# A change to a kernel

A Trainium2 kernel in raw Bass. Each change is traced through the code before it is run; then its result is given, and at the end why.

## The inputs

From the reference program:

~~~python
kernel_name = 'mk_conv_preact_d2_conv_nhwc128_r4_c935c3'
~~~

The reference program's inputs, by name, type and shape:

~~~text
x: float32 [16, 32, 32, 32]
L0_conv_ln_w: float32 [32]
L0_conv_ln_b: float32 [32]
L0_conv_Wq: float32 [32, 128]
L0_conv_Wk: float32 [32, 128]
L0_conv_Wv: float32 [32, 128]
L0_conv_Wg: float32 [32, 128]
L0_conv_bg: float32 [128]
L0_conv_Wo: float32 [128, 32]
L0_conv_bo: float32 [32]
L1_conv_alpha_in: float32 [1]
L1_conv_beta_in: float32 [1]
L1_conv_W_la: float32 [32, 32]
L1_conv_b_la: float32 [32]
L1_conv_W_ga: float32 [32, 32]
L1_conv_b_ga: float32 [32]
L1_conv_W_lb: float32 [32, 32]
L1_conv_b_lb: float32 [32]
L1_conv_W_gb: float32 [32, 32]
L1_conv_b_gb: float32 [32]
L1_conv_alpha_o: float32 [1]
L1_conv_beta_o: float32 [1]
L1_conv_W_go: float32 [32, 32]
L1_conv_b_go: float32 [32]
L1_conv_W_lo: float32 [32, 32]
L1_conv_b_lo: float32 [32]
~~~

## The kernel

This version passes the check below. Parts that the changes do not touch are left out, as marked.

~~~python
import concourse.bass as bass
from concourse import mybir
from contextlib import ExitStack
f32 = mybir.dt.float32
f16 = mybir.dt.float16
bf16 = mybir.dt.bfloat16
ACT = mybir.ActivationFunctionType
ALU = mybir.AluOpType
AX = mybir.AxisListType
N, L, D, H, C = 16, 32, 32, 8, 16
A2, A4 = 4, 8
SB = 4
NS = L // SB
QS = SB * A4
COLS = QS * N
HP = H // 2
EPS = 1e-5
HI, LO = 0, 1
def build(nc, x, ln_w, ln_b, Wq, Wk, Wv, Wg, bg, Wo, bo, al_in, be_in, W_la, b_la, W_ga, b_ga,
          W_lb, b_lb, W_gb, b_gb, al_o, be_o, W_go, b_go, W_lo, b_lo, out):
    ctx = ExitStack()
    with ctx:
        def sb(name, shape, dt=f32):
            return ctx.enter_context(nc.sbuf_tensor(name, shape, dt))
        sem_names = {}
        def sem(name):
            s = ctx.enter_context(nc.semaphore(name))
            sem_names[name] = s
            return s
# ... lines 30 to 37 left out
        Z = sb("Z", [128, 2, A4, 2, A2, D, SB], f16)
        t_sb = sb("t_sb", [128, 2, QS, H, N], f16)
        S_sb = sb("S_sb", [128, QS, A2, N])
        PP = sb("PP", [128, 2, QS, 128], f16)
        P2 = PP[:, 0].rearrange("p q (k m) -> p q k m", k=2)
        PT = PP[:, 1]
# ... lines 44 to 48 left out
        nmax = sb("nmax", [128, 2, 32])
        ident = sb("ident", [128, 128])
        ident16 = sb("ident16", [128, 128], f16)
        seqsum = sb("seqsum", [128, 128])
# ... lines 53 to 95 left out
        ones_bf = sb("ones_bf", [128, 128], bf16)
        ones_col = sb("ones_col", [128, 1])
        col = sb("col", [128, 17])
        g2 = sb("g2", [128, 12, N])
        ksum = sb("ksum", [128, 2, 8])
        ksum2 = sb("ksum2", [128, 2])
        (Bgo, Blo, Ain, Bin, Aout, Bout, V, RV, KR, KS, KT, CV, T0, BGH, RW, BOH, BLH) = range(17)
        gn_sq = th[:, :, :, :].rearrange("p k h c -> p (k h c)").rearrange("p (e m) -> p e m", e=A2)
        gn_x = [S_sb[:, 16 * k:16 * k + 16].rearrange("p q a n -> p (q a n)") for k in (0, 1)]
        z1 = [t_sb[:, k].rearrange("p q h i -> p (q h i)").rearrange("p (a n b) -> p a n b", a=A4, n=N)
              for k in (HI, LO)]
        z1f = [v.rearrange("p (f n b) -> p f n b", f=A4, n=4)
               for v in (zc[:, :, :, :, :].rearrange("p k a b d -> p (k a b d)"), sq[:, :])]
        a_buf = [u_sb[:, 2 * k:2 * k + 2].rearrange("p h q i -> p (h q i)")
                 .rearrange("p (c i) -> p c i", c=D) for k in (0, 1)]
        b_buf = [u_sb[:, 4 + 2 * k:6 + 2 * k].rearrange("p h q i -> p (h q i)")
                 .rearrange("p (c i) -> p c i", c=D) for k in (0, 1)]
        x_perm = u_sb[:, :, :, :].rearrange("p h q i -> p (h q i)").rearrange("p (b e d) -> p b e d", b=L, e=A2)
        bbd = [PP[:, :, :, :].rearrange("p k q m -> p (k q m)").bitcast(f32)
               .rearrange("p (n c j) -> p n c j", n=4, j=L), x_tok[:, :, :, :].rearrange("p a b c -> p (a b c)").rearrange("p (n c j) -> p n c j", n=4, j=L)]
        gt = [S_sb[:, 4 * k:4 * k + 4].rearrange("p q a n -> p (q a n)")
              .rearrange("p (m c a) -> p m (c a)", a=A2, m=2) for k in range(3)]
        x1_nfb = xT[:, :].rearrange("p (b f n) -> p b n f", f=A4, n=N)
        k_sb = og[:, :, :].rearrange("p h c -> p (h c)")
        kT = th[:, :, :, :].rearrange("p k h c -> p (k h c)")
        tg = Z[:, :, :, :, :, :, :].rearrange("p r f k e d b -> p (r f k e d b)").bitcast(f32)
        x2 = tg[:, 4096:8192]
        tg = tg[:, 0:4096]
        pair_n = lambda v, u: v[:, :, 2 * u:2 * u + 2]
        unit4 = lambda v, u: pair_n(v.rearrange("p (b n f) -> p b n f", n=N, f=A4), u)
        unit = lambda v, u: unit4(v, u).rearrange("p b n f -> p b (n f)")
        unit_ps = lambda bank: bank[:, :].rearrange("p (f n b) -> p b n f", f=A4, n=2)
        kT_u = lambda u: kT.rearrange("p (f m) -> p f m", f=A4)[:, :, 64 * u:64 * u + 64]
        z1_u = lambda p, u: z1[p][:, :, 2 * u:2 * u + 2].rearrange("p f n b -> p f (n b)")
        bank_lo = lambda u: PS[(7, 0, 3, 4, 5, 6, 7, 0)[UNITS.index(u)]]
        out_tok = u_sb[:, :, :, :].rearrange("p h q i -> p (h q i)").rearrange("p (a b d) -> p a b d", a=A2, b=L)
        zn_dram = nc.dram_tensor("zn_dram", [N, A4, NS, 2, A2, D * SB], f16, kind="Internal").ap()
        k_dram = nc.dram_tensor("k_dram", [D, A4, A2, N * L], f32, kind="Internal").ap()
        PS = [ctx.enter_context(nc.psum_tensor(f"PS{i}", [128, 512], f32)) for i in range(8)]
        bank_tg = lambda i: PS[i % 3]
        bank_s = lambda i: PS[3 + i % 2]
        bank_b = lambda i: PS[5 + i % 2]
        bank_u = lambda i: PS[(5, 3, 4, 6)[i % 4]]
        bank_o = lambda e: PS[3 + e]
        bank_w = PS[7]
        x_in = [sem(f"x_in{i}") for i in range(A2)]
        wts_in = sem("wts_in")
        wts2_in = sem("wts2_in")
        zeros_w = sem("zeros_w")
# ... lines 145 to 185 left out
        pt_mm = sem("pt_mm")
        pt_ok = [sem("pt_ok0"), sem("pt_ok1")]
        u_mm = sem("u_mm")
        u_ok = sem("u_ok")
        o_mm = sem("o_mm")
        o_ok = sem("o_ok")
        w_mm = sem("w_mm")
        x1_ok = sem("x1_ok")
        x1_sq = sem("x1_sq")
        x1_st = sem("x1_st")
        g2_ok = sem("g2_ok")
        g2_mm = sem("g2_mm")
        bbd_z = sem("bbd_z")
        z1_m = [sem("z1_m0"), sem("z1_m1")]
        z1_h = sem("z1_h")
        z1_l = [sem("z1_l0"), sem("z1_l1")]
        pj_mm = sem("pj_mm")
        pj_th = sem("pj_th")
        pj_ok = sem("pj_ok")
        bbd_ld = [sem("bbd_ld0"), sem("bbd_ld1")]
        k_mm = sem("k_mm")
        k_cp = sem("k_cp")
        k_sq = sem("k_sq")
        k_st = [sem("k_st0"), sem("k_st1")]
        kT_ld = [sem(f"kT_ld{g}") for g in range(4)]
        go_mm = sem("go_mm")
        go_th = sem("go_th")
        k_ok = sem("k_ok")
        ks_mm = sem("ks_mm")
        lo_mm = sem("lo_mm")
        lo_s = sem("lo_s")
        lo_g = sem("lo_g")
        x2_ok = [sem("x2_ok0"), sem("x2_ok1")]
        x2_mm = sem("x2_mm")
        x2_cp = [sem("x2_cp0"), sem("x2_cp1")]
        out_st = sem("out_st")
        LZ, LV = 7, 4
        LOOPS = (NS - 4) // 2
        UNITS = (0, 2, 4, 1, 3, 5, 6, 7)
        POOL_UNITS = (0, 2, 1, 3)
        NZ_MASKS, NZ_Z = 15, 3
        WTS, WTS2 = 16 * 9, 16 * 16
        def bcast(ap, axis, n):
            v = ap.unsqueeze(axis)
            return v.to_broadcast([n if i == axis else s for i, s in enumerate(v.shape)])
        edb = lambda z: z.rearrange("p e b d -> p e d b")
        def wait_zn(engine, j):
            if j == 0:
                engine.wait_ge(ln_0, LZ)
            else:
                engine.wait_ge(ln_z, LZ * j)
        block = ctx.enter_context(nc.Block())
        x_src = x.rearrange("n (f e) b c -> (n f) e (b c)", e=A2)
        out_dst = out.rearrange("n (f e) b c -> (n f) e (b c)", e=A2)
        def sp_store(sp, j, par):
            wait_zn(sp, j)
            sp.dma_start(zn_dram.rearrange("n f s k e m -> (n f) s (k e m)")[:, bass.ds(j, 1)],
                         zn_tok[:, par].rearrange("p k e d b -> p (k e d b)").unsqueeze(1)).then_inc(zn_st[par], 16)
        def sp_period(sp, j, par, half, last=False):
            sp.wait_ge(zT_ok, j + 1)
            if j == 1:
                sp.wait_ge(s_mm, 4)
            for e in range(A2):
                rows = slice(D * e, D * e + D)
                sp.dma_start(zbd[rows, e], znT[rows]).then_inc(zbd_ld, 16)
            if not last:
                sp_store(sp, j + 1, 1 - par)
            else:
                sp.wait_ge(u_mm, 8 * (j - 1))
            sp.wait_ge(zn_st[par], 16 * (half + 1))
            for copy in range(2):
                for e in range(A2):
                    r0 = 64 * copy + N * e
                    sp.dma_start(Z[r0:r0 + N, par, :, :, e].rearrange("p f k d b -> p f k (d b)"),
                                 zn_dram[:, :, bass.ds(j, 1), :, e].rearrange("n f s k m -> n (f s) k m")
                                 ).then_inc(Z_ld[par], 16)
        def k_store(engine, g):
            engine.wait_ge(k_cp, 2 * g + 2)
            src = k_sb.rearrange("p (s c m) -> p s c m", s=2, c=8)[:, g % 2]
            dst = k_dram[:, :, :, 128 * g:128 * g + 128]
            engine.dma_start(dst.rearrange("(c8 c4) f e m -> c4 (f e) c8 m", c4=4)
                             .rearrange("c4 i c8 m -> (c4 i) c8 m"), src).then_inc(k_st[g % 2], 16)
        def k_load(engine, g):
            engine.wait_ge(k_st[g % 2], 16 * (g // 2 + 1))
            for e in range(A2):
                engine.dma_start(kT.rearrange("p (f m) -> p f m", f=A4)[D * e:D * e + D, :, 128 * g:128 * g + 128],
                                 k_dram[:, :, e, 128 * g:128 * g + 128]).then_inc(kT_ld[g], 16)
        @block.sync
        def _(sp):
# ... lines 275 to 299 left out
            sp_store(sp, 0, 0)
            for j in range(3):
                sp_period(sp, j, j % 2, j // 2)
            for it in range(LOOPS):
                for i in range(2):
                    sp_period(sp, 2 * it + 3 + i, 1 - i, it + 1 + i)
            sp_period(sp, NS - 1, 1, NS // 2 - 1, last=True)
            def bbd_load(g):
                sp.wait_ge(pj_ok, 16 * (g + 1))
                if g == 0:
                    sp.wait_ge(bbd_z, 2)
                if g >= 2:
                    sp.wait_ge(k_mm, 2 * (g - 1))
                for n in range(4):
                    rows = slice(L * n, L * n + L)
                    sp.dma_start(bbd[g % 2][rows, n].rearrange("p c j -> p (c j)"),
                                 b_buf[g % 2][rows].rearrange("p c j -> p (c j)")).then_inc(bbd_ld[g % 2], 16)
            bbd_load(0)
            bbd_load(1)
            k_store(sp, 0)
            k_load(sp, 0)
            bbd_load(2)
            k_store(sp, 1)
            k_load(sp, 1)
            bbd_load(3)
            k_store(sp, 2)
            k_load(sp, 2)
            k_store(sp, 3)
            k_load(sp, 3)
            for i in range(0, NS, 2):
                for m in (i, i + 1):
                    sp.wait_ge(x2_cp[m % 2], m // 2 + 1)
                sp.dma_start(out_dst[:, :, SB * D * i:SB * D * (i + 2)],
                             out_tok[:, :, SB * i:SB * (i + 2)].rearrange("p e b d -> p e (b d)")).then_inc(out_st, 16)
            sp.wait_ge(out_st, 16 * (NS // 2))
        def pool_ln_front(pool, j, par):
            z = zc[:, par].rearrange("p e b d -> p e (b d)").rearrange("p e (b d) -> p e b d", d=D)
            if j >= 2:
                wait_zn(pool, j - 2)
            nc.gpsimd.tensor_tensor(z, x_tok[:, :, bass.ds(j * SB, SB), :],
                                    bcast(bcast(gn_r[:, :], 1, SB), 1, A2), ALU.mult).then_inc(ln_z, 1)
            pool.wait_ge(ln_z, LZ * (j - 1) + 1)
            zf = zc[:, par].rearrange("p e b d -> p (e b) d")
            nc.gpsimd.tensor_tensor(zf, zf, bcast(gn_sh[:, :], 1, A2 * SB), ALU.add).then_inc(ln_z, 1)
        def pool_ln_back(pool, j, par):
            zf = zc[:, par].rearrange("p e b d -> p (e b) d")
            pool.wait_ge(ln_v, LV * (j + 1))
            nc.gpsimd.tensor_tensor(ln_rs[:, par], ln_ve[:, par], minus_half[:, 0:A2 * SB], ALU.pow).then_inc(ln_z, 1)
            pool.wait_ge(ln_z, LZ * (j - 1) + 3)
            nc.gpsimd.tensor_tensor(zf, zf, bcast(ln_rs[:, par], 2, D), ALU.mult).then_inc(ln_z, 1)
            pool.wait_ge(ln_z, LZ * (j - 1) + 4)
            nc.gpsimd.tensor_tensor(zf, zf, bcast(w_bc[:, :], 1, A2 * SB), ALU.mult).then_inc(ln_z, 1)
            pool.wait_ge(ln_z, LZ * (j - 1) + 5)
            nc.gpsimd.tensor_tensor(zf, zf, bcast(b_bc[:, :], 1, A2 * SB), ALU.add).then_inc(ln_z, 1)
        def pool_ln_low(pool, j, par):
            pool.wait_ge(ln_a, j + 1)
            nc.gpsimd.tensor_tensor(zn_tok[:, par, LO], edb(zc[:, par]), zn_tok[:, par, HI], ALU.subtract).then_inc(ln_z, 1)
        def pool_norm(pool, m, ks):
            pool.wait_ge(p_rec, 2 * m + ks[0] // 2 + 1)
            for k in ks:
                P = S_sb[:, 8 * k:8 * k + 8].rearrange("p q a n -> p (q a) n")
                nc.gpsimd.tensor_tensor(P, P, bcast(rden[:, 32 * k:32 * k + 32], 2, N), ALU.mult).then_inc(p_nrm, 1)
        def p_low(engine, ops, m, ks):
            for k in ks:
                P = S_sb[:, 8 * k:8 * k + 8].rearrange("p q a n -> p q (a n)")
                engine.wait_ge(p_hi, 4 * m + k + 1)
                ops.tensor_tensor(P2[:, 8 * k:8 * k + 8, LO], P, P2[:, 8 * k:8 * k + 8, HI],
                                  ALU.subtract).then_inc(p_lo, 1)
        def pool_sqx(pool, s):
            pool.wait_ge(x1_ok, s + 1)
            v = xT[:, bass.ds(s * COLS, COLS)]
            nc.gpsimd.tensor_tensor(sqx[:, :], v, v, ALU.mult).then_inc(x1_sq, 1)
# ... lines 372 to 389 left out
        def z1_norm(engine, ops, g, done):
            for n in range(4 * g, 4 * g + 4):
                ops.tensor_scalar(z1f[g % 2][:, :, n % 4], xT[:, :].rearrange("p (b f n) -> p f b n", f=A4, n=N)[:, :, :, n],
                                  g2[:, 10, n:n + 1], g2[:, 11, n:n + 1], ALU.mult, ALU.add).then_inc(done, 1)
        def z1_low(engine, ops, g, done):
            halves = 2 if g == 0 else 1
            for k in range(halves):
                fs = slice(A4 // halves * k, A4 // halves * (k + 1))
                engine.wait_ge(z1_h, g + k + 1 + (g > 0))
                ops.tensor_tensor(z1[LO][:, fs, 4 * g:4 * g + 4], z1f[g % 2][:, fs], z1[HI][:, fs, 4 * g:4 * g + 4],
                                  ALU.subtract).then_inc(done, 1)
        def pool_clear2():
            zeros = lambda v: nc.gpsimd.memset(v, 0.0)
            zeros(B1[:, :, :, :, :].rearrange("p k m d e -> p (k m d e)").bitcast(f32))
            zeros(W1_bd[:, :, :, :, :, :].rearrange("p l k m d e -> p (l k m d e)").bitcast(f32))
            zeros(Wgo_bd[:, :, :, :].rearrange("p l e d -> p (l e d)").bitcast(f32))
            zeros(Wlo_bd[:, :, :].rearrange("p e d -> p (e d)"))
            nc.gpsimd.memset(ones_bf[:, :], 1.0)
            nc.gpsimd.memset(ones_col[:, :], 1.0)
            nc.gpsimd.memset(allsum[:, 0], 1.0 / (A2 * N * D))
            nc.gpsimd.memset(allsum[:, 1], 1.0 / (N * L * L * D)).then_inc(zeros_w2, 1)
        @block.gpsimd
        def _(pool):
            nc.gpsimd.memset(minus_half[:, :], -0.5).then_inc(zeros_z, 1)
            seq = seqsum[:, :].rearrange("p (n f) -> p n f", f=A4)
            chn = chsum[:, :].rearrange("p (e c) -> p e c", c=D)
            nc.gpsimd.memset(ident[:, :], 0.0).then_inc(zeros_z, 1)
            nc.gpsimd.memset(seqsum[:, :], 1.0 / (L * L)).then_inc(zeros_z, 1)
            nc.gpsimd.memset(headmask[:, :], 1.0).then_inc(zeros_z, 1)
            nc.gpsimd.memset(chsum[:, :], 0.0).then_inc(zeros_z, 1)
            pool.wait_ge(zeros_z, 5)
            nc.gpsimd.affine_select(out=ident[:, :], in_=ident[:, :], compare_op=ALU.not_equal, fill=1.0, base=0,
                                    pattern=[[-1, 128]], channel_multiplier=1).then_inc(zeros_z, 1)
            nc.gpsimd.affine_select(out=seq, in_=seq, compare_op=ALU.is_ge, fill=0.0, base=0,
# ... lines 424 to 431 left out
            for k in range(A2):
                if k:
                    pool.wait_ge(zeros_z, 10 + k)
                nc.gpsimd.affine_select(out=chn, in_=chn, compare_op=ALU.not_equal, fill=1.0 / (L * L), base=-D * k,
                                        pattern=[[0, A2], [-1, D]], channel_multiplier=1).then_inc(zeros_z, 1)
            nc.gpsimd.tensor_copy(ident16[:, :], ident[:, :]).then_inc(zeros_z, 1)
            chunk = lambda e: x_tok[:, e].rearrange("p b d -> p (b d)")
            for k in range(2):
# ... lines 440 to 472 left out
        def act_ln_square(act, j, par):
            act.wait_ge(ln_v, LV * j + 2)
            nc.scalar.activation(sq[:, 0:512], zc[:, par].rearrange("p e b d -> p (e b d)"),
                                 ACT.Square).then_inc(ln_q, 1)
        def act_ln_high(act, j, par, half):
            if j == 0:
                act.wait_ge(ln_0, 6)
            else:
                act.wait_ge(ln_z, LZ * (j - 1) + 6)
            if j >= 2:
                act.wait_ge(zn_st[par], 16 * half)
            nc.scalar.copy(zn_tok[:, par, HI], edb(zc[:, par])).then_inc(ln_a, 1)
        def act_znT(act, j):
            if j == 1:
                act.wait_ge(zbd_ld, 64)
            act.wait_ge(zT_mm, j + 1)
            src = bank_w[:, :].bitcast(f16).rearrange("p (k n f) -> p k f n", f=A4, n=N)
            dst = znT[:, :, :].rearrange("p k c -> p (k c)").rearrange("p (k f n) -> p k f n", f=A4, n=N)
            nc.scalar.copy(dst, src).then_inc(zT_ok, 1)
        def act_weights(act):
            for r in range(2):
                nc.scalar.copy(Wv_p[:, r::2, r], wv_in[:, r::2]).then_inc(wprep_a, 1)
            act.wait_ge(wT_mm, 4)
            nc.scalar.mul(w12_f[:, 64:128], PS[6][:, 64:128], 0.5)
            nc.scalar.copy(w12_f[:, 0:64], PS[6][:, 0:64])
            nc.scalar.copy(w12_f[:, 128:192], PS[6][:, 128:192]).then_inc(wprep_a, 1)
        def act_period(act, j, par, half, tail=True, B=True, A=True, LN=True):
            s, m = j - 2, j - 1
            early = j < 2
            def u_copies(ks):
                for k in ks:
                    act.wait_ge(u_mm, 8 * s + k + 1)
                    nc.scalar.copy(u_sb[:, :, 4 * k:4 * k + 4].rearrange("p h q i -> p q h i"),
                                   bank_u(k)[:, :].rearrange("p (q h i) -> p q h i", q=4, h=H)).then_inc(u_ok, 1)
            def p_high(ks):
                for k in ks:
                    act.wait_ge(p_nrm, 4 * m + k + 1)
                    if m >= 1:
                        act.wait_ge(pt_mm, 4 * (m - 1) + k + 1)
                    nc.scalar.copy(P2[:, 8 * k:8 * k + 8, HI],
                                   S_sb[:, 8 * k:8 * k + 8].rearrange("p q a n -> p q (a n)")).then_inc(p_hi, 1)
            def t_high(hs):
                for h in hs:
                    act.wait_ge(t_mm, H * j + h + 1)
                    nc.scalar.copy(t_sb[:, HI, :, h], bank_tg(h)[:, :].rearrange("p (q i) -> p q i", i=N)).then_inc(t_hi, 1)
            def exps(ks):
                for k in ks:
                    act.wait_ge(s_sub, 4 * j + k + 1)
                    v = S_sb[:, 8 * k:8 * k + 8].rearrange("p q a n -> p (q a n)")
                    nc.scalar.activation(v, v, ACT.Exp).then_inc(s_exp, 1)
            def gates(ks):
                for k in ks:
                    act.wait_ge(g_mm, HP * j + k + 1)
                    nc.scalar.activation(th[:, par, k], bank_tg(H + k)[:, :], ACT.Tanh, bias=bg_h[:, :],
                                         scale=0.5).then_inc(g_th, 1)
            def PT_copy(k):
                act.wait_ge(pt_mm, 4 * s + k + 1)
                nc.scalar.copy(PT[:, 8 * k:8 * k + 8].rearrange("p q m -> p (q m)"),
                               bank_b(k)[:, :].bitcast(f16)).then_inc(pt_ok[1], 1)
# ... lines 532 to 542 left out
            if early:
                if j == 0:
# ... lines 545 to 547 left out
                    act_weights(act)
                else:
                    t_high((0, 1, 2))
                    p_high((0, 1))
# ... lines 552 to 559 left out
                if j == 0:
                    act_znT(act, 1)
                else:
                    act_ln_high(act, 2, 0, 1)
                exps((2, 3))
# ... lines 565 to 567 left out
            if tail:
                p_high((0, 1, 2) if A else range(4))
            if A:
                t_high(range(3, H))
# ... lines 572 to 583 left out
        def _(act):
# ... lines 585 to 591 left out
            def xT_copy(i):
                act.wait_ge(xT_mm, i + 1)
                nc.scalar.copy(xT[:, COLS * i:COLS * i + COLS].rearrange("p (b f n) -> p b f n", f=A4, n=N),
                               PS[2 + i % 2][:, :].rearrange("p (b n f) -> p b f n", f=A4, n=N)).then_inc(xT_ok, 1)
# ... lines 596 to 606 left out
            for g in range(A2):
                rows = slice(D * g, D * g + D)
                nc.scalar.mul(A_bd[rows, HI, :, g], PS[1][rows, 0:256].rearrange("p (h d) -> p h d", h=H),
                              0.25).then_inc(wprep_a, 1)
            act.wait_ge(wts_in, WTS)
# ... lines 612 to 633 left out
            def z1_high(g):
                if g == 0:
                    act.wait_ge(z1_m[0], 4)
                else:
                    act.wait_ge(z1_m[1], 4 * g)
                halves = 2 if g == 0 else 1
                for k in range(halves):
                    fs = slice(A4 // halves * k, A4 // halves * (k + 1))
                    nc.scalar.copy(z1[HI][:, fs, 4 * g:4 * g + 4], z1f[g % 2][:, fs]).then_inc(z1_h, 1)
            z1_high(0)
            def gates(g):
                for f in range(A4):
                    if A4 * g + f in (2, 6, 13):
                        z1_high((2, 6, 13).index(A4 * g + f) + 1)
                    i = A4 * g + f
                    act.wait_ge(pj_mm, i + 1)
                    if i >= 3:
                        act.wait_ge(pj_ok, 2 * (i - 2))
                    nc.scalar.activation(gt[i % 3].rearrange("p m x -> p (m x)"), PS[i % 3][:, 0:256],
                                         ACT.Tanh, scale=0.5).then_inc(pj_th, 1)
            def k_copies(g):
                if g == 0:
                    act.wait_ge(z1_l[1], 2)
                for h in range(2):
                    i = 2 * g + h
                    act.wait_ge(k_mm, i + 1)
                    if g >= 2:
                        act.wait_ge(k_st[g % 2], 16)
                    dst = k_sb.rearrange("p (s c m) -> p s c m", s=2, c=8)[:, g % 2, 4 * h:4 * h + 4]
                    nc.scalar.activation(dst.rearrange("p c m -> p (c m)"), PS[3 + i % 4][:, :], ACT.Identity,
                                         accum_out=ksum[:, 0, i:i + 1]).then_inc(k_cp, 1)
                    nc.scalar.activation(sq[:, 512 * h:512 * h + 512], PS[3 + i % 4][:, :], ACT.Square,
                                         accum_out=ksum[:, 1, i:i + 1]).then_inc(k_sq, 1)
            gates(0)
            gates(1)
            k_copies(0)
            gates(2)
            k_copies(1)
            gates(3)
            k_copies(2)
            act.wait_ge(g2_ok, 9)
            def out_gates(js):
                for j in js:
                    act.wait_ge(go_mm, j + 1)
                    nc.scalar.activation(unit4(tg, j), unit_ps(PS[j % 3]), ACT.Tanh,
                                         bias=col[:, BGH:BGH + 1], scale=0.5).then_inc(go_th, 1)
            out_gates(range(0, 6))
            k_copies(3)
            out_gates((6, 7))
            act.wait_ge(k_ok, 8)
            for u in UNITS:
                act.wait_ge(lo_mm, UNITS.index(u) + 1)
                nc.scalar.activation(unit4(x2, u), unit_ps(bank_lo(u)), ACT.Identity, bias=col[:, CV:CV + 1], scale=col[:, KS:KS + 1]).then_inc(lo_s, 1)
            for i in range(0, NS, 2):
                act.wait_ge(x2_mm, i + 1)
                nc.scalar.copy(out_tok[:, :, SB * i:SB * i + SB].rearrange("p e b d -> p b e d"),
                               PS[1 + i % 3][:, :].rearrange("p (b e d) -> p b e d", b=SB, e=A2)).then_inc(x2_cp[0], 1)
        def dve_ln_centre(dve, j, par):
            z = zc[:, par].rearrange("p e b d -> p (e b) d")
            if j == 0:
                dve.wait_ge(ln_0, 2)
            else:
                dve.wait_ge(ln_z, LZ * (j - 1) + 2)
            nc.vector.tensor_reduce(ln_mu[:, par], z, op=ALU.add, axis=AX.X).then_inc(ln_v, 1)
            dve.wait_ge(ln_v, LV * j + 1)
            nc.vector.scalar_tensor_tensor(out=z, in0=bcast(ln_mu[:, par], 2, D), scalar=-1.0 / D, in1=z,
                                           op0=ALU.mult, op1=ALU.add).then_inc(ln_v, 1)
        def dve_ln_rstd(dve, j, par):
            dve.wait_ge(ln_q, j + 1)
            nc.vector.tensor_reduce(ln_var[:, par], sq[:, 0:512].rearrange("p (t d) -> p t d", d=D), op=ALU.add,
                                    axis=AX.X).then_inc(ln_v, 1)
            dve.wait_ge(ln_v, LV * j + 3)
            nc.vector.tensor_scalar(ln_ve[:, par], ln_var[:, par], 1.0 / D, EPS, ALU.mult, ALU.add).then_inc(ln_v, 1)
        def dve_sums(dve, m, ks):
            for k in ks:
                dve.wait_ge(s_exp, 4 * m + k + 1)
                nc.vector.tensor_reduce(sums[:, 32 * k:32 * k + 32], S_sb[:, 8 * k:8 * k + 8]
                                        .rearrange("p q a n -> p (q a) n"), op=ALU.add, axis=AX.X).then_inc(p_sum, 1)
        def dve_stats(dve, s):
            dve.wait_ge(x1_ok, s + 1)
            nc.vector.tensor_reduce(st1[:, 0, bass.ds(s, 1)].rearrange("p s n -> p (s n)"),
                                    xT[:, bass.ds(s * COLS, COLS)].rearrange("p (q n) -> p n q", n=N),
                                    op=ALU.add, axis=AX.X).then_inc(x1_st, 1)
            dve.wait_ge(x1_sq, s + 1)
            nc.vector.tensor_reduce(st1[:, 1, bass.ds(s, 1)].rearrange("p s n -> p (s n)"),
                                    sqx[:, :].rearrange("p (q n) -> p n q", n=N),
                                    op=ALU.add, axis=AX.X).then_inc(x1_st, 1)
        def dve_reciprocal(dve, m, half):
            dve.wait_ge(p_sum, 4 * m + 2 * half + 2)
            if m >= 1:
                dve.wait_ge(p_nrm, 4 * m)
            nc.vector.reciprocal(rden[:, 64 * half:64 * half + 64], sums[:, 64 * half:64 * half + 64]).then_inc(p_rec, 1)
        def dve_gate_weights(dve):
            dve.wait_ge(wprep_a, 6)
            nc.vector.tensor_tensor(Wg_s[:, LO], wg_in[:, :, :].rearrange("p h c -> p (h c)"), Wg_s[:, HI],
                                    ALU.subtract).then_inc(wprep, 1)
        def dve_period(dve, j, par, tail=True, B=True, A=True, LN=True, stats=True):
# ... lines 731 to 749 left out
            def gate_o(ks):
                for k in ks:
                    dve.wait_ge(o_mm, HP * s + k + 1)
                    dve.wait_ge(g_th, HP * s + k + 1)
                    nc.vector.scalar_tensor_tensor(out=og[:, k], in0=th[:, par, k], scalar=1.0, in1=bank_o(k)[:, :],
                                                   op0=ALU.add, op1=ALU.mult).then_inc(o_ok, 1)
            for h in range(H if A else 0):
                if h == 3 and B:
                    gate_o(range(A2))
# ... lines 759 to 772 left out
            for k in range(4 if A else 0):
                S = bank_s(k)[:, :].rearrange("p (r n) -> p r n", n=N)
# ... lines 775 to 792 left out
        def dve_weights2(dve):
            dve.wait_ge(zeros_w2, 1)
            dve.wait_ge(wprep_a, 9)
            for g in range(A2):
                rows = slice(D * g, D * g + D)
                for kind in range(2):
                    nc.vector.tensor_copy(W1_bd[rows, HI, kind, :, :, g].rearrange("p m d -> p (m d)"),
                                          w12_f[rows, 64 * kind:64 * kind + 64]).then_inc(wprep2, 1)
                nc.vector.tensor_copy(Wgo_bd[rows, HI, g], w12_f[rows, 128:160]).then_inc(wprep2, 1)
                nc.vector.tensor_copy(Wlo_bd[rows, g], w12_f[rows, 160:192]).then_inc(wprep2, 1)
            dve.wait_ge(wprep2, 16)
            for g in range(A2):
                rows = slice(D * g, D * g + D)
                for kind in range(2):
                    nc.vector.tensor_tensor(W1_bd[rows, LO, kind, :, :, g].rearrange("p m d -> p (m d)"),
                                            w12_f[rows, 64 * kind:64 * kind + 64],
                                            W1_bd[rows, HI, kind, :, :, g].rearrange("p m d -> p (m d)"),
                                            ALU.subtract).then_inc(wprep2, 1)
                nc.vector.tensor_tensor(Wgo_bd[rows, LO, g], w12_f[rows, 128:160], Wgo_bd[rows, HI, g],
                                        ALU.subtract).then_inc(wprep2, 1)
        def dve_biases2(dve):
# ... lines 814 to 826 left out
            for r in range(3):
                row = slice(32 * r, 32 * r + 1)
                nc.vector.tensor_copy(B1[row, :, :, :, :].rearrange("p k m d e -> p (k m d) e"),
                                      bcast(b1_s[row, r].rearrange("p k m d -> p (k m d)"), 2, A2)).then_inc(wprep2, 1)
            assert n + 3 == WPREP2
        def zero(v):
            return nc.vector.memset(v, 0.0)
        @block.vector
        def _(dve):
# ... lines 836 to 838 left out
            def gn_reduce(out, v):
                return nc.vector.tensor_reduce(out, v.rearrange("p (b d) -> p d b", d=D), op=ALU.add, axis=AX.X)
# ... lines 841 to 889 left out
            for g in range(A2):
                rows = slice(D * g, D * g + D)
                nc.vector.scalar_tensor_tensor(out=A_bd[rows, LO, :, g], in0=PS[1][rows, 0:256]
                                               .rearrange("p (h d) -> p h d", h=H), scalar=0.25,
                                               in1=A_bd[rows, HI, :, g], op0=ALU.mult,
                                               op1=ALU.subtract).then_inc(wprep, 1)
            dve_ln_centre(dve, 1, 1)
# ... lines 897 to 907 left out
            def step(n, ins):
                ins.then_inc(g2_ok, 1)
                dve.wait_ge(g2_ok, n)
# ... lines 911 to 940 left out
            for i in range(4 * A4):
                g, f = divmod(i, A4)
                if f == 0 and g >= 2:
                    dve.wait_ge(k_mm, 2 * (g - 1))
                    dve.wait_ge(bbd_ld[g % 2], 64 * (g // 2))
                dve.wait_ge(pj_th, i + 1)
                lin = PS[i % 3][:, 256:512].rearrange("p (m c a) -> p m c a", a=A2, m=2)
                for m, dst in ((0, a_buf), (1, b_buf)):
                    nc.vector.scalar_tensor_tensor(out=dst[g % 2][:, :, A2 * f:A2 * f + A2],
                                                   in0=gt[i % 3][:, m].rearrange("p (c a) -> p c a", a=A2),
                                                   scalar=1.0, in1=lin[:, m], op0=ALU.add,
                                                   op1=ALU.mult).then_inc(pj_ok, 1)
                if i == 2:
                    z1_low(dve, nc.vector, 1, z1_l[0])
            def kstep(n, ins):
                ins.then_inc(k_ok, 1)
                dve.wait_ge(k_ok, n)
            dve.wait_ge(k_cp, 8)
            dve.wait_ge(k_sq, 8)
            kstep(1, nc.vector.tensor_reduce(ksum2[:, :], ksum[:, :, :], op=ALU.add, axis=AX.X))
            dve.wait_ge(ks_mm, 1)
            kstep(2, nc.vector.tensor_copy(g2[:, 0, 0:2], PS[7][:, 0:2]))
            kstep(3, nc.vector.scalar_tensor_tensor(out=col[:, V:V + 1], in0=g2[:, 0, 0:1], scalar=g2[:, 0, 0:1],
                                                    in1=g2[:, 0, 1:2], op0=ALU.mult, op1=ALU.subtract))
            kstep(4, nc.vector.tensor_scalar(col[:, RV:RV + 1], col[:, V:V + 1], -1.0, EPS, ALU.mult, ALU.add))
            kstep(5, nc.vector.tensor_scalar(col[:, T0:T0 + 1], g2[:, 0, 0:1], -1.0, None, ALU.mult))
            dve.wait_ge(rsq_k, 1)
            kstep(6, nc.vector.tensor_scalar(col[:, KS:KS + 1], col[:, KR:KR + 1], col[:, Aout:Aout + 1], 0.5,
                                             ALU.mult, ALU.mult))
            dve.wait_ge(g2_ok, 18)
            kstep(7, nc.vector.tensor_scalar(col[:, KT:KT + 1], col[:, KS:KS + 1], col[:, T0:T0 + 1],
                                             col[:, BOH:BOH + 1], ALU.mult, ALU.add))
            kstep(8, nc.vector.tensor_scalar(col[:, CV:CV + 1], col[:, KT:KT + 1], col[:, RW:RW + 1],
                                             col[:, BLH:BLH + 1], ALU.mult, ALU.add))
            dve.wait_ge(go_th, 8)
            for i, u in enumerate(UNITS):
                dve.wait_ge(lo_s, i + 1)
                nc.vector.scalar_tensor_tensor(out=unit(x2, u), in0=unit(tg, u), scalar=1.0, in1=unit(x2, u),
                                               op0=ALU.add, op1=ALU.mult).then_inc(lo_g, 1)
                if u not in POOL_UNITS:
                    dve.wait_ge(lo_g, i + 1)
                    nc.vector.tensor_tensor(unit4(x2, u), unit4(x2, u), pair_n(x1_nfb, u), ALU.add).then_inc(x2_ok[1], 1)
            for i in range(1, NS, 2):
                dve.wait_ge(x2_mm, i + 1)
                nc.vector.tensor_copy(out_tok[:, :, SB * i:SB * i + SB].rearrange("p e b d -> p b e d"),
                                      PS[1 + i % 3][:, :].rearrange("p (b e d) -> p b e d", b=SB, e=A2)
                                      ).then_inc(x2_cp[1], 1)
        def mm(o, l, r, start=True, stop=True):
            return nc.tensor.matmul(o, l, r, start=start, stop=stop)
        def split_mm(o, wt, mv):
            mm(o, wt[HI], mv[HI], True, False)
            mm(o, wt[LO], mv[HI], False, False)
            return mm(o, wt[HI], mv[LO], False, True)
        def pe_znT(pe, j, par):
            wait_zn(pe, j)
            if j >= 3:
                pe.wait_ge(x1_ok, j - 2)
            zt = bank_w[:, :].bitcast(f16)
            tok = zn_tok[:, par].rearrange("p k e d b -> p k (e d) b")
            for k in (HI, LO):
                for b in range(SB):
                    at = 128 * (SB * k + b)
                    last = nc.tensor.transpose(zt[:, at:at + 128], tok[:, k, :, b], ident16[:, :])
            last.then_inc(zT_mm, 1)
        def pe_t(pe, j, hs=range(H)):
            if hs[0] == 0:
                pe.wait_ge(zT_ok, j + 1)
            for h in hs:
                if h >= 3:
                    pe.wait_ge(t_lo, H * j + h - 2)
                elif j >= 1:
                    pe.wait_ge(g_th, HP * (j - 1) + h + 2)
                split_mm(bank_tg(h)[:, :], [A_bd[:, k, h].rearrange("p e d -> p (e d)") for k in (HI, LO)],
                         [znT[:, k] for k in (HI, LO)]).then_inc(t_mm, 1)
        def pe_gate(pe, j, ks):
            for k in ks:
                if k < 3:
                    pe.wait_ge(t_lo, H * j + H - 2 + k)
                else:
                    pe.wait_ge(g_th, HP * j + 1)
            for n, (w, z) in enumerate(((HI, HI), (LO, HI), (HI, LO))):
                for k in ks:
                    rows = slice(D * k, D * k + D)
                    last = mm(bank_tg(H + k)[:, :], Wg_s[rows, w], znT[rows, z], n == 0, n == 2)
                    if n == 2:
                        last.then_inc(g_mm, 1)
        def pe_scores(pe, j, ks):
            if ks[0] == 0:
# ... lines 1029 to 1032 left out
            for k in ks:
# ... lines 1034 to 1037 left out
                for q in range(8 * k, 8 * k + 8):
                    last = split_mm(bank_s(k)[:, 64 * (q % 8):64 * (q % 8) + 64],
                                    [t_sb[:, p, q].rearrange("p h i -> p (h i)") for p in (HI, LO)],
                                    [zbd[:, :, p, N * q:N * q + N] for p in (HI, LO)])
                last.then_inc(s_mm, 1)
        def pe_PT(pe, s, ks):
            if ks[0] == 0 and s >= 1:
                pe.wait_ge(o_ok, HP * s)
            for k in ks:
                pe.wait_ge(p_lo, 4 * s + k + 1)
                if k >= 2:
                    pe.wait_ge(pt_ok[k % 2], 2 * s + 1)
                for q in range(8 * k, 8 * k + 8):
                    last = nc.tensor.transpose(bank_b(k)[:, :].bitcast(f16)[:, 128 * (q % 8):128 * (q % 8) + 128],
                                               P2[:, q].rearrange("p k m -> p (k m)"), ident16[:, :])
                last.then_inc(pt_mm, 1)
        def pe_u(pe, s, par, half):
            pe.wait_ge(Z_ld[par], 128 * (half + 1))
            for k in range(8):
# ... lines 1057 to 1060 left out
                for q in range(4 * k, 4 * k + 4):
                    b, f = divmod(q, A4)
                    o = bank_u(k)[:, 128 * (q % 4):128 * (q % 4) + 128]
                    Zq = Z[:, par, f].rearrange("p k e d b -> p k (e d) b")[:, :, :, b]
                    mm(o, Zq[:, HI], PT[:, q], True, False)
                    last = mm(o, Zq[:, LO], PT[:, q], False, True)
                last.then_inc(u_mm, 1)
        def pe_o(pe, s):
            pe.wait_ge(u_ok, 8 * (s + 1))
            for r in range(2):
                for c in range(HP):
                    for k in range(A2):
                        rows = slice(D * k, D * k + D)
                        last = mm(bank_o(k)[32 * c:32 * c + 32],
                                  Wv_p[rows, 2 * c + r].rearrange("p r c -> p (r c)"),
                                  u_sb[rows, 2 * c + r].rearrange("p q i -> p (q i)"), r == 0, r == 1)
                        if r == 1 and c == HP - 1:
                            last.then_inc(o_mm, 1)
        def pe_out(pe, s):
            for k in range(A2):
                pe.wait_ge(o_ok, HP * s + k + 1)
                last = mm(bank_w[D * k:D * k + D], Wo_h[:, :], og[:, k])
            last.then_inc(w_mm, 1)
        def pe_period(pe, j, par, half, B=True, A=True):
            s = j - 2
# ... lines 1086 to 1115 left out
            pe_out(pe, s)
        @block.tensor
        def _(pe):
            pe.wait_ge(wts_in, WTS)
            pe.wait_ge(zeros_z, NZ_MASKS)
            for k in range(2):
                last = nc.tensor.transpose(PS[4][:, D * k:D * k + D], wq_in[:, k], ident[0:D, 0:D])
            last.then_inc(wT_mm, 1)
            pe.wait_ge(gn_ok, 4)
            mm(PS[0][:, 0:2 * D], seqsum[:, :], gn_sum[:, :, :].rearrange("p k d -> p (k d)")).then_inc(gn_mm, 1)
            pe.wait_ge(xp_ok, A2)
            for i in range(NS):
                if i >= 2:
                    pe.wait_ge(xT_ok, i - 1)
                for b in range(SB):
                    last = nc.tensor.transpose(PS[2 + i % 2][:, 128 * b:128 * b + 128],
                                               x_perm[:, SB * i + b].rearrange("p e d -> p (e d)"), ident[:, :])
                last.then_inc(xT_mm, 1)
                if i == 5:
                    pe_znT(pe, 0, 0)
                if i == 4:
                    pe.wait_ge(wprep, 3)
                    for h in range(H):
                        last = mm(PS[1][:, D * h:D * h + D], wqTm[:, h], wkT[:, :])
                    last.then_inc(wT_mm, 1)
            pe.wait_ge(wts2_in, WTS2)
            nc.tensor.transpose(PS[6][:, 0:128], w1_in[:, :, :].rearrange("p g d -> p (g d)"),
                                ident[:, :]).then_inc(wT_mm, 1)
            nc.tensor.transpose(PS[6][:, 128:192], w2_in[:, :, :].rearrange("p g d -> p (g d)"),
                                ident[0:64, 0:64]).then_inc(wT_mm, 1)
            pe.wait_ge(xT_ok, NS)
            pe.wait_ge(wprep, 7)
# ... lines 1148 to 1155 left out
            pe.wait_ge(g2_ok, 1)
            mm(PS[0][:, 0:2 * N], chsum[:, :], g2[:, 0:2].rearrange("p k n -> p (k n)")).then_inc(g2_mm, 1)
            pe.wait_ge(g2_ok, 8)
            mm(PS[1][:, 0:1], allsum[:, 0], col[:, V:V + 1]).then_inc(g2_mm, 1)
            mm(PS[2][:, 0:1], Wlo_bd[:, :, :].rearrange("p e d -> p (e d)"), ones_col[:, :]).then_inc(g2_mm, 1)
            pe.wait_ge(g2_ok, 10)
            def project(g):
                for f in range(A4):
# ... lines 1164 to 1167 left out
                    if i >= 3:
                        pe.wait_ge(pj_ok, 2 * (i - 2))
                    o = PS[i % 3][:, :]
                    zz = [z1[p][:, f, 4 * g:4 * g + 4].rearrange("p n b -> p (n b)") for p in (HI, LO)]
                    W = [W1_bd[:, p].rearrange("p k m d e -> p (k m d e)") for p in (HI, LO)]
                    mm(o, ones_bf[:, :], B1[:, :, :, :, :].rearrange("p k m d e -> p (k m d e)"), True, False)
                    if news:
                        pe.wait_ge(z1_h, 1 + f // 4 if g == 0 else g + 2)
                    mm(o, zz[HI], W[HI], False, False)
                    mm(o, zz[HI], W[LO], False, False)
                    if news:
                        pe.wait_ge(z1_l[g // 2], (1 + f // 4, 3, 1, 2)[g])
                    mm(o, zz[LO], W[HI], False, True).then_inc(pj_mm, 1)
            def triangle(g):
                pe.wait_ge(bbd_ld[g % 2], 64 * (g // 2 + 1))
                for h in range(2):
                    i = 2 * g + h
                    if i >= 4:
                        pe.wait_ge(k_sq, i - 3)
                    for c in range(16 * h, 16 * h + 16):
                        c8, c4 = divmod(c, 4)
                        last = mm(PS[3 + i % 4][L * c4:L * c4 + L, 128 * (c8 % 4):128 * (c8 % 4) + 128],
                                  a_buf[g % 2][:, c], bbd[g % 2][:, :, c])
                    last.then_inc(k_mm, 1)
            project(0)
            project(1)
            triangle(0)
            project(2)
            triangle(1)
            project(3)
            triangle(2)
            def out_gates(js):
                for j in js:
                    if j < 3:
                        pe.wait_ge(pj_ok, 64)
                    else:
                        pe.wait_ge(go_th, j - 2)
                    split_mm(PS[j % 3][:, :], [Wgo_bd[:, p].rearrange("p e d -> p (e d)") for p in (HI, LO)],
                             [z1_u(p, j) for p in (HI, LO)]
                             ).then_inc(go_mm, 1)
            out_gates(range(0, 6))
            triangle(3)
            out_gates((6,))
            pe.wait_ge(k_ok, 1)
            mm(PS[7][:, 0:2], allsum[:, 1], ksum2[:, :]).then_inc(ks_mm, 1)
            out_gates((7,))
            def lo(u):
                mm(bank_lo(u)[:, :], Wlo_bd[:, :, :].rearrange("p e d -> p (e d)"), kT_u(u)).then_inc(lo_mm, 1)
            for u, engine_sem, n in ((0, k_ok, 2),
                                     (2, go_th, 8),
                                     (4, k_sq, 8), (1, k_sq, 8), (3, k_sq, 8), (5, k_sq, 8),
                                     (6, lo_s, 1), (7, lo_s, 2)):
                pe.wait_ge(engine_sem, n)
                pe.wait_ge(kT_ld[u // 2], 64)
                lo(u)
            for i in range(NS):
                if i == 0:
                    pe.wait_ge(x2_ok[0], len(POOL_UNITS))
                    pe.wait_ge(x2_ok[1], len(UNITS) - len(POOL_UNITS))
                if i >= 3:
                    pe.wait_ge(x2_cp[(i - 3) % 2], (i - 3) // 2 + 1)
                for b in range(SB):
                    at = 128 * (SB * i + b)
                    last = nc.tensor.transpose(PS[1 + i % 3][:, 128 * b:128 * b + 128], x2[:, at:at + 128], ident[:, :])
                last.then_inc(x2_mm, 1)
_INS = ["x", "L0_conv_ln_w", "L0_conv_ln_b", "L0_conv_Wq", "L0_conv_Wk", "L0_conv_Wv", "L0_conv_Wg", "L0_conv_bg",
        "L0_conv_Wo", "L0_conv_bo", "L1_conv_alpha_in", "L1_conv_beta_in", "L1_conv_W_la", "L1_conv_b_la",
        "L1_conv_W_ga", "L1_conv_b_ga", "L1_conv_W_lb", "L1_conv_b_lb", "L1_conv_W_gb", "L1_conv_b_gb",
        "L1_conv_alpha_o", "L1_conv_beta_o", "L1_conv_W_go", "L1_conv_b_go", "L1_conv_W_lo", "L1_conv_b_lo"]
def kernel(**inputs):
    import numpy as _np
    import concourse.bacc as _bacc
    from concourse.bass_utils import run_bass_kernel_spmd as _run
    nc = _bacc.Bacc("TRN2", target_bir_lowering=False, num_devices=1)
    arrays, args = {}, []
    for name in _INS:
        a = _np.ascontiguousarray(inputs[name])
        arrays[f"in_{name}"] = a
        args.append(nc.dram_tensor(f"in_{name}", a.shape, mybir.dt.from_np(a.dtype), kind="ExternalInput").ap())
    out = nc.dram_tensor("out_x", (N, L, L, D), f32, kind="ExternalOutput").ap()
# ... lines 1248 to 1251 left out
~~~

## The check

Each version is built for the chip and then run in the instruction-level simulator with its race detector on. The run must end, and the outputs must be finite and agree with the reference within bounds. A version can fail by a data race, a semaphore race, a deadlock, NaN or inf, wrong values, a read of memory that it has not written, or a refusal by the build. The simulator fills memory that was never written with NaN and refuses most reads of bytes that still belong to an earlier tile. The race detector takes semaphore waits and drains, with what follows from them, as order. Queue order serves between TensorE's matmuls and transposes, except in the row-tile case below; on another engine it does not order a compute instruction's write after an earlier compute instruction's read, whatever the distance. It also counts as data races, when nothing orders them, two engines on one PSUM bank and 32-partition quadrant, reads included; two matmuls from different row tiles of one tiling mode into one bank and quadrant; and two Pool instructions in which different Q7 cores both read or both write the same 16 partitions, the cores being counted from each operand's start partition. A wait on an engine's compute instruction covers its earlier compute instructions. Most reads of SBUF or PSUM bytes last written under another tensor's name are refused, padding included.

## Change 1, to the kernel above

~~~diff
--- before.py
+++ after.py
@@ -117,6 +117,7 @@
               .rearrange("p (m c a) -> p m (c a)", a=A2, m=2) for k in range(3)]
         x1_nfb = xT[:, :].rearrange("p (b f n) -> p b n f", f=A4, n=N)
         k_sb = og[:, :, :].rearrange("p h c -> p (h c)")
+        k_last = k_sb[:, 1024:2048]
         kT = th[:, :, :, :].rearrange("p k h c -> p (k h c)")
         tg = Z[:, :, :, :, :, :, :].rearrange("p r f k e d b -> p (r f k e d b)").bitcast(f32)
         x2 = tg[:, 4096:8192]
@@ -207,11 +208,13 @@
         k_cp = sem("k_cp")
         k_sq = sem("k_sq")
         k_st = [sem("k_st0"), sem("k_st1")]
-        kT_ld = [sem(f"kT_ld{g}") for g in range(4)]
+        kT_ld = [sem(f"kT_ld{g}") for g in range(3)]
         go_mm = sem("go_mm")
         go_th = sem("go_th")
         k_ok = sem("k_ok")
         ks_mm = sem("ks_mm")
+        k3_mm = sem("k3_mm")
+        k3_ok = sem("k3_ok")
         lo_mm = sem("lo_mm")
         lo_s = sem("lo_s")
         lo_g = sem("lo_g")
@@ -321,11 +324,8 @@
             bbd_load(2)
             k_store(sp, 1)
             k_load(sp, 1)
-            bbd_load(3)
             k_store(sp, 2)
             k_load(sp, 2)
-            k_store(sp, 3)
-            k_load(sp, 3)
             for i in range(0, NS, 2):
                 for m in (i, i + 1):
                     sp.wait_ge(x2_cp[m % 2], m // 2 + 1)
@@ -660,7 +660,13 @@
                     if g >= 2:
                         act.wait_ge(k_st[g % 2], 16)
                     dst = k_sb.rearrange("p (s c m) -> p s c m", s=2, c=8)[:, g % 2, 4 * h:4 * h + 4]
-                    nc.scalar.activation(dst.rearrange("p c m -> p (c m)"), PS[3 + i % 4][:, :], ACT.Identity,
+                    if g < 3:
+                        dst, src = dst.rearrange("p c m -> p (c m)"), PS[3 + i % 4][:, :]
+                    else:
+                        act.wait_ge(k_sq, i - 1)
+                        dst = k_last.rearrange("p (i c) -> p c i", c=D)[:, 16 * h:16 * h + 16]
+                        src = PS[3 + i % 4][:, :].rearrange("p (c i) -> p c i", c=16)
+                    nc.scalar.activation(dst, src, ACT.Identity,
                                          accum_out=ksum[:, 0, i:i + 1]).then_inc(k_cp, 1)
                     nc.scalar.activation(sq[:, 512 * h:512 * h + 512], PS[3 + i % 4][:, :], ACT.Square,
                                          accum_out=ksum[:, 1, i:i + 1]).then_inc(k_sq, 1)
@@ -677,9 +683,9 @@
                     act.wait_ge(go_mm, j + 1)
                     nc.scalar.activation(unit4(tg, j), unit_ps(PS[j % 3]), ACT.Tanh,
                                          bias=col[:, BGH:BGH + 1], scale=0.5).then_inc(go_th, 1)
-            out_gates(range(0, 6))
+            out_gates(range(0, 2))
             k_copies(3)
-            out_gates((6, 7))
+            out_gates(range(2, A4))
             act.wait_ge(k_ok, 8)
             for u in UNITS:
                 act.wait_ge(lo_mm, UNITS.index(u) + 1)
@@ -973,6 +979,10 @@
             kstep(8, nc.vector.tensor_scalar(col[:, CV:CV + 1], col[:, KT:KT + 1], col[:, RW:RW + 1],
                                              col[:, BLH:BLH + 1], ALU.mult, ALU.add))
             dve.wait_ge(go_th, 8)
+            for h in range(2):
+                dve.wait_ge(k3_mm, h + 1)
+                nc.vector.tensor_copy(kT.rearrange("p (f m) -> p f m", f=A4)[:, 4 * h:4 * h + 4, 384:512],
+                                      PS[3 + h][:, :].rearrange("p (f m) -> p f m", f=4)).then_inc(k3_ok, 1)
             for i, u in enumerate(UNITS):
                 dve.wait_ge(lo_s, i + 1)
                 nc.vector.scalar_tensor_tensor(out=unit(x2, u), in0=unit(tg, u), scalar=1.0, in1=unit(x2, u),
@@ -1205,20 +1215,41 @@
                     split_mm(PS[j % 3][:, :], [Wgo_bd[:, p].rearrange("p e d -> p (e d)") for p in (HI, LO)],
                              [z1_u(p, j) for p in (HI, LO)]
                              ).then_inc(go_mm, 1)
-            out_gates(range(0, 6))
-            triangle(3)
-            out_gates((6,))
+            def triangle_last():
+                pe.wait_ge(pj_ok, 64)
+                for h in range(2):
+                    pe.wait_ge(k_sq, h + 3)
+                    for c in range(16 * h, 16 * h + 16):
+                        for n in range(4):
+                            rows = slice(L * n, L * n + L)
+                            last = mm(PS[5 + h][rows, L * (c % 16):L * (c % 16) + L], b_buf[1][rows, c], a_buf[1][rows, c])
+                    last.then_inc(k_mm, 1)
+            def transpose_last():
+                pe.wait_ge(k_cp, 8)
+                pe.wait_ge(k_sq, 6)
+                for f in range(A4):
+                    last = nc.tensor.transpose(PS[3 + f // 4][:, 128 * (f % 4):128 * (f % 4) + 128],
+                                               k_last[:, 128 * f:128 * f + 128], ident[:, :])
+                    if f % 4 == 3:
+                        last.then_inc(k3_mm, 1)
+            out_gates(range(0, 2))
+            triangle_last()
+            out_gates(range(2, 6))
+            transpose_last()
             pe.wait_ge(k_ok, 1)
             mm(PS[7][:, 0:2], allsum[:, 1], ksum2[:, :]).then_inc(ks_mm, 1)
-            out_gates((7,))
+            out_gates((6, 7))
             def lo(u):
                 mm(bank_lo(u)[:, :], Wlo_bd[:, :, :].rearrange("p e d -> p (e d)"), kT_u(u)).then_inc(lo_mm, 1)
             for u, engine_sem, n in ((0, k_ok, 2),
                                      (2, go_th, 8),
-                                     (4, k_sq, 8), (1, k_sq, 8), (3, k_sq, 8), (5, k_sq, 8),
+                                     (4, k3_ok, 1), (1, k3_ok, 2), (3, k_sq, 8), (5, k_sq, 8),
                                      (6, lo_s, 1), (7, lo_s, 2)):
                 pe.wait_ge(engine_sem, n)
-                pe.wait_ge(kT_ld[u // 2], 64)
+                if u < 6:
+                    pe.wait_ge(kT_ld[u // 2], 64)
+                else:
+                    pe.wait_ge(k3_ok, 2)
                 lo(u)
             for i in range(NS):
                 if i == 0:
~~~

### Trace

1. Hunks in order.
- Views: `k_last = k_sb[:, 1024:2048]`, inside `og`.
- Semaphores: `kT_ld` shrinks to 3; `k3_mm` and `k3_ok` are new.
- SP: `bbd_load(3)`, `k_store(sp, 3)` and `k_load(sp, 3)` go.
- ACT `k_copies`: group 3 writes `k_last` through a permuted view, with a `k_sq` wait.
- ACT `out_gates`: split 0-1, `k_copies(3)`, then 2-7.
- DVE: two copies from PS[3] and PS[4] into `kT` columns 384:512, incrementing `k3_ok`.
- PE: `triangle_last` (PS[5], PS[6]), `transpose_last` (PS[3], PS[4]), new gate order, new `lo` waits.

2. Layout of the old group 3. `a_buf[g % 2][:, c]` against `bbd[...][:, :, c]` gives K[c,i,n,j] = sum over k of a[(n k),c,i]·b[(n k),c,j]. The store and load put it at kT[32e+c, f, 128g+32n+j], with i = 4f+e (A4=8, A2=4). Does the new path land there? `mm(PS[5 + h][rows, 32*(c%16)...], b_buf[1][rows, c], a_buf[1][rows, c])` puts K at partition 32n+j, column 32(c%16)+i. ACT views this as (c i) with c=16, and writes `k_last` "(i c)" at slice 16h:16h+16, so element (c,i) goes to column 32i+c.
- c=0,i=0: column 0. c=17,i=5: h=1, PSUM column 37, `k_last` column 177 = 128·1+32·1+17, so f=1, e=1.
- c=31,i=31: column 1023, the end of the slice.
Transpose f takes columns 128f to 128f+127 and yields partition 32e+c, column 32n+j. f=0..3 go to PS[3], f=4..7 to PS[4]. DVE writes f = 4h..4h+3 at 384:512. The layout matches at both ends and in the middle.

3. Dtypes and shapes. SP queue DMAs moved `b_buf` to the f32 view `bbd`, and `k_sb` through the f32 `k_dram` to `kT`. HWDGE cannot cast, according to the Trainium skill's DMA page, so `u_sb`, `og` and `th` are f32. Transposes use the f32 `ident` into f32 banks. Each PSUM tile used is at most 512 columns. `kT` is 8·512 columns, so the DVE output [128,4,128] fits, with input [128,4,128] from a single bank. ACT and DVE may both read PSUM, and each DVE copy has one PSUM input.

4. Is the ACT form with `accum_out` and a 3-D view sound? Source and destination are both [128,16,32], and the accumulator is one column, `ksum[:, 0, i:i + 1]`. The ScalarE table page has it add results along the free dimension. The set of values over i=6,7 is the same 1024 per partition, distributed over other partitions; `allsum[:, 1]` then sums over partitions with a constant. No printed call pairs a 3-D view with the accumulator, so a small builder risk remains. The Square call keeps its 2-D form.

5. Row tiles in `triangle_last`. Operands start at partition 32n and outputs at 32n, so tile (32n, 32n). Does any bank and quadrant receive two row tiles? Quadrant n of PS[5] is written only by row tile n for all 16 values of c, and PS[6] likewise. Different quadrants are allowed. Earlier full-height writes to PS[5] and PS[6] (i=2, 3) are separated by `pe.wait_ge(k_sq, h + 3)`: 3 for PS[5], 4 for PS[6]. Each matmul starts and stops its own group in columns that no other group accumulates into, so cleared bits do no harm. K=32, M=32 f32 operands at partition 96 already occur in `pe_o`.

6. The increment sits only on the n=3 matmul of the last c. Does it cover row tiles 0 to 2? The check says a wait on an engine's compute instruction covers earlier compute instructions of that engine, and the TensorE page says matmuls finish in program order with one increment on the last being sound. ACT's `act.wait_ge(k_mm, i + 1)` at 7 and 8 therefore covers all 64 matmuls of each half.

7. Inputs of `triangle_last`. DVE makes 32 trips with two increments, so `pj_ok` 64 means `a_buf[1]` and `b_buf[1]` hold group 3. Before DVE overwrote them it waited `k_mm` 4 (triangle(1) done) and `bbd_ld[1]` 64 (load 1 done). With load 3 gone, `bbd_ld[1]` totals 64; its remaining printed waits ask 64. `k_mm` still totals 8.

8. `k_last` bytes. They were last read by store 1. `act.wait_ge(k_st[g % 2], 16)` for g=3 is met by that store alone, now the only one on `k_st[1]`. Store 2 reads slot 0 concurrently, columns 0:1024, disjoint. The new `k_sq` waits ask 5 and 6, both posted by ACT's own squares through i=5, so they pass. The two half writes interleave as 16-column runs without overlap. PE reads only after `k_cp` 8.

9. PS[3] and PS[4]. Last ACT readers were i=4 and i=5, both covered by `pe.wait_ge(k_sq, 6)`. DVE reads after `k3_mm` 1 and 2, while PE is in the other bank or elsewhere. `lo(4)` into PS[3] waits `k3_ok` 1, and `lo(1)` into PS[4] waits 2. `lo(3)` and `lo(5)` into PS[5], PS[6] wait `k_sq` 8, after both ACT reads. `lo(0)` uses PS[7] after `k_ok` 2; `lo(2)` uses PS[0] after `go_th` 8, past gate j=6.

10. `kT` bytes. Units 0 to 5 read columns below 384 with `kT_ld[0..2]` at 64 each (four DMAs of 16). Units 6 and 7 read 384:512 and wait `k3_ok` 2. Does the DVE write trail the old readers of `th`? Those were `gate_o` on DVE; `o_ok` feeds PE, whose much later `k3_mm` DVE waits on, so an order by semaphores exists. Writes by loads touch other columns.

11. Deadlock walk. PE: gates 0,1; `triangle_last` (pj_ok 64, k_sq 3 and 4, all from completed earlier groups); gates 2 to 5 need `go_th` 1, 2, 3. ACT: gates 0,1; `k_copies(3)` needs k_mm 7 and 8, already issued by PE; then gate 2 gives `go_th` 3 for j=5. `transpose_last` needs k_cp 8, met. DVE's step 1 needs k_cp and k_sq 8; PE then issues the PS[7] matmul. Gates 6 and 7 need `go_th` 4 and 5. DVE reaches `go_th` 8 and its copies without any `lo`, so `k3_ok` cannot cycle. ACT's `k_ok` 8 precedes the copies. `rsq_k` is raised in left-out lines that the diff does not touch.

12. Tail. `out_tok` overwrites `a_buf` and `b_buf` after `x2_mm`, later on PE than `triangle_last`. The remaining `bbd` loads were waited for by triangles 0 to 2. A left-out Pool use of `kT_ld[3]` cannot be ruled out by print, but all printed loads and waits of group 3 are gone.

13. Weighing: no fault was found. The riskiest new access is the DVE write and PE read of `kT` columns 384:512, closed by `pe.wait_ge(k3_ok, 2)`; next is the diagonal row-tile output, closed by each quadrant having one row tile. The forecast is that the version will pass, with a slight doubt over the accumulator with the permuted view.

Verdict before the run: it passes the check (chance of passing: 88 in 100).

### Result

The version passed the check. It also gave the right result on a Trainium2 chip.

## Why change 1 passed

A near version was refused by the build:

~~~text
AssertionError: matmul: the stationary operand (lhsT) lowers to [[2048, 128], [1, 4], [32, 32]], which must be a [K, M] pattern with exactly one free dimension (got 3 dims including the partition dim); slice or rearrange lhsT so its free dims merge (the compiler back end: "RHS AP can only have one free dimension")
  line 1273, in kernel: build(nc, *args, out)
  line 1121, in build: @block.tensor
  line 1232, in _: transpose_last()
  line 1225, in transpose_last: last = nc.tensor.transpose(PS[3 + f // 4][:, 128 * (f % 4):128 * (f % 4) + 128],
~~~

From that version to this one:

~~~diff
--- before.py
+++ after.py
@@ -118,5 +118,5 @@
         x1_nfb = xT[:, :].rearrange("p (b f n) -> p b n f", f=A4, n=N)
         k_sb = og[:, :, :].rearrange("p h c -> p (h c)")
-        k_last = k_sb[:, 1024:2048].rearrange("p (c f e) -> p c f e", c=D, f=A4)
+        k_last = k_sb[:, 1024:2048]
         kT = th[:, :, :, :].rearrange("p k h c -> p (k h c)")
         tg = Z[:, :, :, :, :, :, :].rearrange("p r f k e d b -> p (r f k e d b)").bitcast(f32)
@@ -661,5 +661,11 @@
                         act.wait_ge(k_st[g % 2], 16)
                     dst = k_sb.rearrange("p (s c m) -> p s c m", s=2, c=8)[:, g % 2, 4 * h:4 * h + 4]
-                    nc.scalar.activation(dst.rearrange("p c m -> p (c m)"), PS[3 + i % 4][:, :], ACT.Identity,
+                    if g < 3:
+                        dst, src = dst.rearrange("p c m -> p (c m)"), PS[3 + i % 4][:, :]
+                    else:
+                        act.wait_ge(k_sq, i - 1)
+                        dst = k_last.rearrange("p (i c) -> p c i", c=D)[:, 16 * h:16 * h + 16]
+                        src = PS[3 + i % 4][:, :].rearrange("p (c i) -> p c i", c=16)
+                    nc.scalar.activation(dst, src, ACT.Identity,
                                          accum_out=ksum[:, 0, i:i + 1]).then_inc(k_cp, 1)
                     nc.scalar.activation(sq[:, 512 * h:512 * h + 512], PS[3 + i % 4][:, :], ACT.Square,
@@ -1224,5 +1230,5 @@
                 for f in range(A4):
                     last = nc.tensor.transpose(PS[3 + f // 4][:, 128 * (f % 4):128 * (f % 4) + 128],
-                                               k_last[:, :, f].rearrange("p c e -> p e c"), ident[:, :])
+                                               k_last[:, 128 * f:128 * f + 128], ident[:, :])
                     if f % 4 == 3:
                         last.then_inc(k3_mm, 1)
~~~

The easiest place to break was the data operand of the last transposes. Each must gather, for one f, the columns ordered (e c), because `kT` wants partition 32e+c.

The near version left `k_last` in (c f e) order and asked PE to permute: `k_last[:, :, f].rearrange("p c e -> p e c")`. The build printed that operand as `[[2048, 128], [1, 4], [32, 32]]`. The steps 1 and 32 cannot merge, and the message states the rule: lhsT must have exactly one free dimension. The refusal was at the `nc.tensor.transpose` call in `transpose_last`.

Here the permutation moves to the ScalarE copy, `dst = k_last.rearrange("p (i c) -> p c i", c=D)[:, 16 * h:16 * h + 16]`, so K[c, i] goes to column 32i+c. With i = 4f+e that is 128f+32e+c. `k_last[:, 128 * f:128 * f + 128]` is then one contiguous run, already in (e c) order, and the transpose yields partition 32e+c. The ScalarE write takes the 3-D destination and source views; the build accepted them together with `accum_out`.

The scattered write needs the old bytes free: `k_st[1]` at 16 covers store 1, the only store left on that slot. PE reads after `pe.wait_ge(k_cp, 8)`.

The trace in hindsight. The forecast was right. Step 2 decided it: column 32i+c and the slice at 128f give partition 32e+c, and its samples recount (c=17, i=5: PSUM column 37, `k_last` column 177). Steps 5 to 11 close the bank, semaphore and deadlock risks. Step 3 checked dtypes and sizes of the operands but did not count the free dimensions of the stationary one, the rule on which the near version failed; the contiguous slice satisfies it. The result settles step 4's doubt about `accum_out` with a 3-D view, in simulator and on chip, and step 12's about a left-out use of `kT_ld[3]`. Step 11 left `rsq_k` to left-out lines.

To carry over. When a DMA re-layout is replaced by a PE transpose, count the free dimensions of the operand that becomes lhsT after merging; a permutation that does not merge cannot stay in that operand: here it sits in the preceding copy, with the column formula checked against the transpose's output partitions.
